# A change to a kernel

A Trainium2 kernel in raw Bass. Each change is traced through the code before it is run; then its result is given, and at the end why.

## The inputs

The reference program's inputs, by name, type and shape:

~~~text
x: float32 [6250, 256]
src: int32 [200000]
dst: int32 [200000]
L0_gnn_w1: float32 [256, 256]
L0_gnn_b1: float32 [256]
L0_gnn_g1: float32 [256]
L0_gnn_bt1: float32 [256]
L0_gnn_wg: float32 [512, 512]
L0_gnn_bg: float32 [512]
L0_gnn_gg: float32 [512]
L0_gnn_btg: float32 [512]
L0_gnn_w2: float32 [256, 512]
L0_gnn_b2: float32 [256]
L0_gnn_g2: float32 [256]
L0_gnn_bt2: float32 [256]
L0_ffn_Wr: float32 [256, 8]
L0_ffn_br: float32 [8]
L0_ffn_W1: float32 [8, 256, 256]
L0_ffn_b1: float32 [8, 256]
L0_ffn_g1: float32 [8, 256]
L0_ffn_be1: float32 [8, 256]
L0_ffn_m1: float32 [8, 256]
L0_ffn_v1: float32 [8, 256]
L0_ffn_W2: float32 [8, 256, 256]
L0_ffn_b2: float32 [8, 256]
L0_ffn_g2: float32 [8, 256]
L0_ffn_be2: float32 [8, 256]
L0_ffn_m2: float32 [8, 256]
L0_ffn_v2: float32 [8, 256]
L0_ffn_Wo: float32 [8, 256, 256]
L0_ffn_bo: float32 [8, 256]
~~~

## The kernel

This version passes the check below. Parts that the changes do not touch are left out, as marked.

~~~python
from contextlib import ExitStack
import numpy as np
import concourse.bass as bass
from concourse import mybir
F32 = mybir.dt.float32
F32R = mybir.dt.float32r
BF16 = mybir.dt.bfloat16
I32 = mybir.dt.int32
ALU = mybir.AluOpType
ACT = mybir.ActivationFunctionType
AXX = mybir.AxisListType.X
P = 128
N = 6250
C = 256
KC = C // P
E = 200000
NE = 8
NT = -(-N // P)
TPC = 7
NCH = NT // TPC
CW = TPC * P
NP = NT * P
TAIL = N - (NT - 1) * P
CUT = 512
# ... lines 25 to 45 stand in the diff
NEG = -1.0e37
SLOT = 32
KSTACK = 2 * SLOT + NE
FAR = 8191
# ... lines 50 to 56 stand in the diff
        self.base = -(-nc.sbuf_base // 64) * 64
        self.top = nc.sbuf_usable_end
    def region(self, *names_sizes):
        at, out = self.base, {}
# ... lines 61 to 65 left out
    def at(self, name, shape, dtype, offset):
        return self.nc.alloc_sbuf_tensor_at(name, shape, dtype, offset=offset)
def build(nc, io):
    ctx = ExitStack()
    with ctx:
        plan = Plan(nc)
        spare = []
        def sem(name):
            return spare.pop() if spare else ctx.enter_context(nc.semaphore(name))
        gates = {}
        def wait(eng, s, value):
            eng.wait_ge(s, value)
            if not isinstance(value, int):
                eng.sem_inc(gates[eng.engine], 1)
        for e, nm in ((nc.tensor, "pe"), (nc.vector, "dve"), (nc.scalar, "act"), (nc.gpsimd, "pool"), (nc.sync, "sp")):
            gates[e.engine] = sem("gate_" + nm)
        ztab = nc.dram_tensor("ztab", (NP, C), F32, kind="Internal").ap()
        res_d = nc.dram_tensor("res_d", (NP, C), F32, kind="Internal").ap()
        runs = nc.dram_tensor("runs", (N + P * WIN, C), F32, kind="Internal").ap()
# ... lines 85 to 91 stand in the diff
        common, free0 = plan.region(*small)
        ident = plan.at("ident", [P, P], F32, common["ident"])
# ... lines 94 to 98 left out
        def sub(base, *names_sizes):
            at, out = base, {}
            for name, size in names_sizes:
                out[name] = at
                at += -(-size // 64) * 64
                assert at <= plan.top, (name, at, plan.top)
            return out
# ... lines 106 to 128 left out
        ps = ctx.enter_context(nc.psum_tensor("ps", [P, 8, 512], F32))
        def banks(b, n):
            return ps[:, b:b + n, :].rearrange("p b n -> p (b n)")
# ... lines 132 to 153 left out
        def windows(eng, tile, dram, s):
            full = dram[0:(P - 1) * WIN].rearrange("(p w) -> p w", w=WIN)
            eng.dma_start(tile[0:112, :], full[0:112, :]).then_inc(s, 16)
            eng.dma_start(tile[112:P - 1, :], full[112:P - 1, :]).then_inc(s, 16)
            eng.dma_start(tile[P - 1:P, 0:LASTW], dram[(P - 1) * WIN:E].rearrange("(a w) -> a w", a=1)).then_inc(s, 16)
        def tile_of(arr, c, t):
            return arr[:, bass.ds(c * TPC + t, 1), :].rearrange("p a n -> p (a n)")
        def layer_stats(dve, arr, c, s_done):
# ... lines 162 to 167 left out
            dve.sem_inc(s_done, 1)
# ... lines 169 to 172 left out
        def pairs(eng, body):
# ... lines 174 to 177 left out
            body(NCH - 2, 1, False)
            body(NCH - 1, 0, False)
        def chunks(eng, body):
# ... lines 181 to 189 stand in the diff
        ring = plan.at("ring", [P, STEPS, C], F32, low["ring"])
        src_i = plan.at("src_i", [P, WIN], I32, places["src"])
        pen = plan.at("pen", [P, WIN], F32, places["pen"])
# ... lines 193 to 199 left out
        zc = plan.at("zc", [P, KC, CW], F32, q["zc"])
        tabc = plan.at("tabc", [P, TPC, C], F32, q["tabc"])
# ... lines 202 to 215 stand in the diff
        stage = plan.at("stage", [P, NG, GRP], I32, p2["stage"])
        tri = plan.at("tri", [P, P], F32, low["tri"])
        ones = plan.at("ones", [P, P], F32, low["ones"])
        cnt = plan.at("cnt", [P, 6, NT], F32, p2["cnt"])
        zr = plan.at("zr", [P, P], BF16, p2["zr"])
        rowi = plan.at("rowi", [1, 2 * P], I32, p2["rowi"])
        rowf = plan.at("rowf", [1, 2 * P], F32, p2["rowf"])
        node_i = plan.at("node_i", [P, NT], I32, p2["node"])
        nodef = plan.at("nodef", [P, NT], F32, p2["nodef"])
# ... lines 225 to 231 stand in the diff
        s_zero, s_idn, s_wh, s_wl, s_sgn = sem("s_zero"), sem("s_idn"), sem("s_wh"), sem("s_wl"), sem("s_sgn")
        s_mv, s_sd, s_h0, s_T, s_hi, s_lo = sem("s_mv"), sem("s_sd"), sem("s_h0"), sem("s_T"), sem("s_hi"), sem("s_lo")
        s_Z, s_zc, s_TT, s_tab, s_zst = sem("s_Z"), sem("s_zc"), sem("s_TT"), sem("s_tab"), sem("s_zst")
        s_xr, s_tfree, s_store, s_late = sem("s_xr"), sem("s_tfree"), sem("s_store"), sem("s_late")
        s_bnd, s_src, s_zts = sem("s_bnd"), sem("s_src"), sem("s_zts")
        s_bnv, s_bsd = sem("s_bnv"), sem("s_bsd")
# ... lines 238 to 244 left out
        def bn_vectors(dve, blocks, gamma, beta, a, c, s_var, s_sqrt, nth):
# ... lines 246 to 248 left out
            dve.sem_inc(s_var, 1)
            dve.wait_ge(s_sqrt, nth)
# ... lines 251 to 257 left out
        def bn_sqrt(act, blocks, s_var, s_sqrt, nth):
            act.wait_ge(s_var, nth)
            act.activation(bsd[:, 0:blocks], bmv[:, 0:blocks, 1], ACT.Sqrt, bias=dv("eps")).then_inc(s_sqrt, 1)
        def rows(dram, c, last):
            return dram[bass.ds(c * CW, CW), :].rearrange("(t p) n -> p t n", p=P)
        with nc.Block() as block:
            @block.sync
            def _(sp):
# ... lines 266 to 269 left out
                def store(c, last):
# ... lines 271 to 307 left out
            def _(pool):
# ... lines 309 to 317 left out
                def body(c, last):
                    xs = x_all[:, bass.ds(c * TPC, TPC), :]
                    wait(pool, s_h0, c + 1)
                    pool.tensor_tensor(xs, xs, h0c[:], ALU.add).then_inc(s_xr, 1)
# ... lines 322 to 332 left out
            def _(act):
# ... lines 334 to 344 left out
                def z_out(c):
                    wait(act, s_zst, c + 1)
                    wait(act, s_zts, 16 * c + 16)
                    for m in range(KC):
                        wait(act, s_Z, 2 * c + m + 1)
                        act.activation(zc[:, m, :], banks(4 + 2 * m, 2)[:, 0:CW], ACT.Identity,
                                       bias=dv("sb1", m), scale=dv("sgn", m)).then_inc(s_zc, 1)
                def keep(c):
                    wait(act, s_TT, c + 1)
                    wait(act, s_tfree, c + 1)
                    act.activation(tabc[:].rearrange("p t n -> p (t n)"), banks(4, 4)[:, 0:TPC * C], ACT.Copy).then_inc(s_tab, 1)
# ... lines 356 to 369 left out
            def _(dve):
# ... lines 371 to 383 left out
                dve.sem_inc(s_sgn, 1)
# ... lines 385 to 397 left out
                def low(c):
                    wait(dve, s_hi, c + 1)
                    dve.tensor_tensor(h0l[:], psk(), h0h[:].bitcast(F32), ALU.subtract).then_inc(s_lo, 1)
                def z_stats(c, last=False):
                    wait(dve, s_zc, 2 * c + 2)
                    for m in range(KC):
                        for j, (a, w) in enumerate(LASTP if last else PIECES):
                            r = dve.bn_stats(bnst[:, m, bass.ds(2 * c + j, 1), :].rearrange("p a n -> p (a n)"), zc[:, m, a:a + w])
                    r.then_inc(s_zst, 1)
                def digits(g):
# ... lines 408 to 418 stand in the diff
                        dve.tensor_scalar(dig_i[:].bitcast(F32), dig_i[:].bitcast(F32), dst0, None, ALU.is_equal, ALU.add,
                                          accum_out=first_len)
# ... lines 421 to 453 left out
            def _(pe):
# ... lines 455 to 478 left out
                with pe.Fori(0, NCH - 1) as c:
                    mm(c)
                    turn(c + 1)
# ... lines 482 to 490 stand in the diff
        zh = plan.at("zh", [P, NT, C], F32R, places["gT"])
        zl = plan.at("zl", [P, NT, C], F32R, places["gT"] + MAT)
# ... lines 493 to 505 left out
        fixi = plan.at("fixi", [P, 1], I32, p2["fixi"])
# ... lines 507 to 537 stand in the diff
                for g in range(NG):
                    for j in range(GRP):
# ... lines 540 to 620 stand in the diff
                sp.wait_ge(s_late, 32)
# ... lines 622 to 748 stand in the diff
                bn_vectors(dve, KC, dv("tmp")[:, 0:2], vec("bt1"), dv("a1"), dv("c1"), s_bnv, s_bsd, 1)
# ... lines 750 to 765 stand in the diff
                dve.tensor_tensor_scan(excl, total, total, 0.0, ALU.add, ALU.bypass)
# ... lines 767 to 781 left out
                dve.tensor_tensor(dv("bgx"), vec("bg"), ps[:, 3, 0:GM], ALU.add).then_inc(s_bgx, 1)
# ... lines 783 to 794 left out
                dve.sem_inc(s_c4, 1)
                dve.wait_ge(s_wah, 1)
                for k in range(KC):
# ... lines 798 to 840 stand in the diff
                for m in range(GM):
                    for k in range(KC):
                        r = pe.matmul(ps[:, 3, m:m + 1], war[:, k, m * P:(m + 1) * P], dv("c1", k), start=k == 0, stop=k == KC - 1)
                r.then_inc(s_bgxp, 1)
# ... lines 845 to 851 stand in the diff
                        if j:
# ... lines 853 to 857 left out
        s_fg, s_fx = sem("s_fg"), sem("s_fx")
        with nc.Block() as block:
            @block.vector
            def _(dve):
# ... lines 862 to 883 left out
                dve.tensor_tensor(fix[:], ps[:, 5, 0:C], fix[:], ALU.max).then_inc(s_p2d, 1)
# ... lines 885 to 920 left out
        with nc.Block() as block:
# ... lines 922 to 928 left out
            def _(pool):
                def body(c, last):
                    wait(pool, s_px, c + 1)
                    for t in range(TPC):
                        pool.indirect_dma_start(gm[:, t, :], None, runs,
                                                bass.IndirectOffsetOnAxis(ap=pos_stage[:, t:t + 1], axis=0)).then_inc(s_gm[t], 16)
# ... lines 935 to 952 left out
            def _(dve):
# ... lines 954 to 958 left out
                def low(c, par):
                    wait(dve, s_mh, c + 1)
                    for k in range(KC):
                        r = dve.scalar_tensor_tensor(out=ml[:, par, k, :], in0=psk()[:, k, :], scalar=dv("a1", k),
                                                     in1=mh[:, par, k, :].bitcast(F32), op0=ALU.mult, op1=ALU.subtract)
                    r.then_inc(s_ml, 1)
# ... lines 965 to 1018 left out
        with nc.Block() as block:
# ... lines 1020 to 1024 left out
            def _(act):
                def body(c, last):
                    for j in range(2):
                        wait(act, s_ul, 2 * c + j + 1)
                        for k in range(GM):
                            r = act.activation(u[:, j, k, :], gT[:, k, bass.ds(c * CW + j * HW, HW)], ACT.Gelu_apprx_tanh,
                                               bias=dv("cg", k), scale=dv("ag", k))
                        r.then_inc(s_u, 1)
                        act.drain()
                        wait(act, s_O, 2 * c + j + 1)
                        act.activation(uh[:, j, 0:2, :], u[:, j, 0:2, :], ACT.Copy).then_inc(s_uh, 1)
# ... lines 1036 to 1039 left out
                def body(c, last):
                    for j in range(2):
                        wait(pool, s_u, 2 * c + j + 1)
                        wait(pool, s_O, 2 * c + j + 1)
                        pool.tensor_copy(uh[:, j, 2:GM, :], u[:, j, 2:GM, :]).then_inc(s_up, 1)
# ... lines 1045 to 1049 left out
                def low(n, j):
                    wait(dve, s_uh, n + 1)
                    wait(dve, s_up, n + 1)
                    dve.tensor_tensor(ul[:, j, :, :], u[:, j, :, :], uh[:, j, :, :].bitcast(F32), ALU.subtract).then_inc(s_ul, 1)
# ... lines 1054 to 1077 left out
                def body(c, last):
                    for j in range(2):
                        wait(pe, s_ul, 2 * c + j + 3)
                        wait(pe, s_oev, 2 * c + j + 1)
                        for m in range(KC):
                            cols = slice(m * P, (m + 1) * P)
                            r = three(pe, ps[:, 2 * j + m, 0:HW],
                                      [((w2h[:, k, cols], w2l[:, k, cols]), (uh[:, j, k, :], ul[:, j, k, :]))
                                       for k in range(GM)], True, True)
                        r.then_inc(s_O, 1)
# ... lines 1088 to 1312 left out
                def low(l, m, hi, lo):
                    dve.wait_ge(s_ev, 4 * l + 2 * m + 2)
                    dve.tensor_tensor(lo[:, m, :], av[:, m, :], hi[:, m, :].bitcast(F32), ALU.subtract).then_inc(s_hl6, 1)
# ... lines 1316 to 1538 left out
    io = {k: nc.dram_tensor("in_" + k, v.shape, I32 if v.dtype.kind == "i" else F32, kind="ExternalInput").ap() for k, v in data.items()}
# ... lines 1540 to 1543 left out
~~~

## The check

Each version is built for the chip and then run in the instruction-level simulator with its race detector on. The run must end, and the outputs must be finite and agree with the reference within bounds. A version can fail by a data race, a semaphore race, a deadlock, NaN or inf, wrong values, a read of memory that it has not written, or a refusal by the build. The simulator fills memory that was never written with NaN and refuses most reads of bytes that still belong to an earlier tile.

## Change 1, to the kernel above

~~~diff
--- before.py
+++ after.py
@@ -25,21 +25,22 @@
 PIECES = ((0, CUT), (CUT, CW - CUT))
 LASTP = ((0, CUT), (CUT, CW - CUT - (NP - N)))
 HW = CW // 2
-GRP = 4
-NG = 11
+GRP = 6
+NG = 7
 STEPS = GRP * NG
-ROUNDS = 35
-REST = 24
+ROUNDS = 37
+REST = 10
 WIN = ROUNDS * STEPS + REST
-PSLOT = STEPS - GRP
-PG = ROUNDS - 1
+NPE = 4
+PSLOT = STEPS - NPE
+PG = ROUNDS - 2
 SLOTS = 7
-NDVE = (NT + 1) // 2
-NACT = NT // 2
+BD = (1, 3, 5)
+BA = (0, 2, 4, 6)
 GM = 4
 LASTW = E - (P - 1) * WIN
-HCOL = 46
-HB = ((0, 10), (10, 19), (19, 28), (28, 37), (37, 46))
+HR = 32
+HCOL = NG * NG
 PIECE = KC * NT * P // 16
 EPS = 1e-5
 BN_EPS = 0.001
@@ -50,7 +51,7 @@
 EW = 3 * KC * C
 PW = EW // 2
 STEPN = NE * (NT // TPC)
-assert NCH * TPC == NT and WIN * P >= E and (P - 1) * WIN < E and PG * HCOL == WIN and PG % 2 == 0 and PG == 4 * NE + 2
+assert NCH * TPC == NT and WIN * P >= E and (P - 1) * WIN < E and HR * HCOL >= WIN and HR == 4 * NE and SLOTS * NG == NT
 class Plan:
     def __init__(self, nc):
         self.nc = nc
@@ -85,7 +86,7 @@
         wsp = nc.dram_tensor("wsp", (NE, P, 2 * EW), F32, kind="Internal").ap()
         zT_d = nc.dram_tensor("zT_d", (P, KC, NP), F32, kind="Internal").ap()
         zs_d = nc.dram_tensor("zs_d", (P, 2, KC, NP), F32, kind="Internal").ap()
-        srcT_d = nc.dram_tensor("srcT_d", (PG, GRP * P), F32, kind="Internal").ap()
+        srcT_d = nc.dram_tensor("srcT_d", (PG, NPE * P), F32, kind="Internal").ap()
         MAT = KC * NP * 4
         small = [("ident", P * 4), ("vecs", 2048), ("stats", 4 * 2 * NCH * 6 * 4), ("fine", 2048),
                  ("pos", NT * 4), ("pos_stage", 64)]
@@ -181,9 +182,9 @@
             with eng.Fori(0, NCH - 1) as c:
                 body(c, False)
             body(NCH - 1, True)
-        places = sub(free0, ("zT", MAT), ("gT", 2 * MAT), ("ring", 0), ("src", WIN * 4), ("pen", WIN * 4), ("oh", SLOTS * GRP * P * 4),
+        places = sub(free0, ("zT", MAT), ("gT", 2 * MAT), ("ring", 0), ("src", WIN * 4), ("pen", WIN * 4), ("oh", SLOTS * NPE * P * 4),
                      ("part", PIECE * 4 + 4096), ("part_hi", PIECE * 4), ("free", 0))
-        low = sub(places["zT"], ("ring", STEPS * C * 4), ("ids", 2 * GRP * P * 4), ("tri", P * 4), ("ones", P * 4))
+        low = sub(places["zT"], ("ring", STEPS * C * 4), ("ids", 2 * NPE * P * 4), ("tri", P * 4), ("ones", P * 4))
         assert low["ones"] + P * 4 <= places["gT"]
         places["ids"] = low["ids"]
         gT = plan.at("gT", [P, GM, NP], F32, places["gT"])
@@ -202,14 +203,14 @@
         w1r = plan.at("w1r", [P, KC, C], F32, q["w1"])
         w1h = plan.at("w1h", [P, KC, C], F32R, q["w1h"])
         w1l = plan.at("w1l", [P, KC, C], F32R, q["w1l"])
-        p2 = sub(places["free"], ("lo16", WIN * 2), ("hi16", WIN * 2), ("oh_lo", 2 * 10 * P * 2), ("oh_hi", 2 * 10 * NT * 2),
+        p2 = sub(places["free"], ("lo16", HR * HCOL * 2), ("hi16", HR * HCOL * 2), ("oh_lo", NG * P * 2), ("oh_hi", NG * NT * 2), ("more", 4 * 1024 + 512),
                  ("io_lo", P * 2), ("io_hi", NT * 2 + 2), ("stage", NG * GRP * 4),
                  ("cnt", 6 * NT * 4), ("zr", P * 2), ("rowi", 2 * P * 4), ("rowf", 2 * P * 4), ("node", NT * 4), ("nodef", NT * 4),
                  ("nodeneg", NT * 4), ("fixi", 64))
-        lo16 = plan.at("lo16", [P, WIN], BF16, p2["lo16"])
-        hi16 = plan.at("hi16", [P, WIN], BF16, p2["hi16"])
-        oh_lo = plan.at("oh_lo", [P, 2, 10, P], BF16, p2["oh_lo"])
-        oh_hi = plan.at("oh_hi", [P, 2, 10, NT], BF16, p2["oh_hi"])
+        lo16 = plan.at("lo16", [P, HR * HCOL], BF16, p2["lo16"])
+        hi16 = plan.at("hi16", [P, HR * HCOL], BF16, p2["hi16"])
+        oh_lo = plan.at("oh_lo", [P, NG, P], BF16, p2["oh_lo"])
+        oh_hi = plan.at("oh_hi", [P, NG, NT], BF16, p2["oh_hi"])
         iota = plan.at("iota_i", [P, P], I32, places["part_hi"])
         io_lo = plan.at("io_lo", [P, P], BF16, p2["io_lo"])
         io_hi = plan.at("io_hi", [P, NT], BF16, p2["io_hi"])
@@ -225,7 +226,7 @@
         nodeneg = plan.at("nodeneg", [P, NT], F32, p2["nodeneg"])
         dst_i = plan.at("dst_i", [P, WIN], I32, places["oh"])
         dig_i = plan.at("dig_i", [P, WIN], I32, low["ring"])
-        assert WIN * 4 <= SLOTS * GRP * P * 4
+        assert WIN * 4 <= SLOTS * NPE * P * 4
         first_len = fine[:, 500:501]
         dst0 = fine[:, 501:502]
         s_x, s_xt, s_vec, s_w1, s_dst = sem("s_x"), sem("s_xt"), sem("s_vec"), sem("s_w1"), sem("s_dst")
@@ -408,11 +409,13 @@
                     if g == 0:
                         dve.tensor_scalar(dig_i[:], dst_i[:], P - 1, None, ALU.bitwise_and)
                         dve.drain()
-                        dve.tensor_copy(lo16[:], dig_i[:])
+                        dve.tensor_copy(lo16[:, 0:WIN], dig_i[:])
+                        dve.memset(lo16[:, WIN:HR * HCOL], 0.0)
                     elif g == 1:
                         dve.tensor_scalar(dig_i[:], dst_i[:], 7, None, ALU.logical_shift_right)
                         dve.drain()
-                        dve.tensor_copy(hi16[:], dig_i[:])
+                        dve.tensor_copy(hi16[:, 0:WIN], dig_i[:])
+                        dve.memset(hi16[:, WIN:HR * HCOL], float(FAR >> 7))
                     else:
                         dve.tensor_copy(dig_i[:].bitcast(F32), dst_i[:])
                         dve.drain()
@@ -482,9 +485,9 @@
                     table(c)
                 mm(NCH - 1)
                 table(NCH - 1)
-        oh = plan.at("oh", [P, SLOTS, 4 * P], F32R, places["oh"])
-        ids = plan.at("ids", [P, 2, 4 * P], F32, places["ids"])
-        srcf = plan.at("srcf", [P, PG * 4], F32, places["part_hi"] + P * 4)
+        oh = plan.at("oh", [P, SLOTS, NPE * P], F32R, places["oh"])
+        ids = plan.at("ids", [P, 2, NPE * P], F32, places["ids"])
+        srcf = plan.at("srcf", [P, PG * NPE], F32, places["part_hi"] + P * 4)
         part = plan.at("part", [P, PIECE], F32, places["part"])
         part_hi = plan.at("part_hi", [P, PIECE], F32R, places["part_hi"])
         srcTs = plan.at("srcTs", [P, 2, P], F32, places["part"])
@@ -507,31 +510,34 @@
         s_g = [sem(f"s_g{k}") for k in range(NG)]
         s_st = [sem(f"s_st{k}") for k in range(NG)]
         s_zr = [sem(f"s_zr{k}") for k in range(NCH)]
-        s_ids = [sem(f"s_ids{k}") for k in range(2)]
         s_zs = [sem(f"s_zs{k}") for k in range(3)]
-        s_ch, s_stage, s_oh, s_cnt = sem("s_ch"), sem("s_stage"), sem("s_oh"), sem("s_cnt")
-        s_ohd, s_oha, s_ohf, s_ab, s_pe = sem("s_ohd"), sem("s_oha"), sem("s_ohf"), sem("s_ab"), sem("s_pe")
+        s_ids, s_ch, s_stage, s_oh, s_cnt = sem("s_ids"), sem("s_ch"), sem("s_stage"), sem("s_oh"), sem("s_cnt")
+        s_ohd, s_oha, s_ohf, s_ab, s_pe, s_acc0 = sem("s_ohd"), sem("s_oha"), sem("s_ohf"), sem("s_ab"), sem("s_pe"), sem("s_acc0")
         s_zh, s_zl, s_srcf, s_srcT, s_srcS, s_srcD = sem("s_zh"), sem("s_zl"), sem("s_srcf"), sem("s_srcT"), sem("s_srcS"), sem("s_srcD")
         s_row, s_c1, s_c2, s_c3, s_c4, s_c5, s_c6, s_c7, s_p2d = (sem(f"s_c{k}_") for k in range(9))
         s_wa, s_wd, s_bgx, s_bgxp, s_wah, s_wal, s_A, s_aev = (sem("s2_" + k) for k in "wa wd bgx bgxp wah wal A aev".split())
         s_part, s_xh, s_xl, s_xs = sem("s_part"), sem("s_xhi"), sem("s_xlo"), sem("s_xst")
         NHALF = 2 * NCH
+        ND, NA = NG * len(BD), NG * len(BA)
         def run_rows(step, n):
             return runs[N:, :].rearrange("(p w) n -> p (w n)", w=WIN)[:, bass.ds(step * C, n * C)]
-        def two_rounds(eng, body):
-            body(0, 0, 1, None)
+        def rounds(eng, body):
+            body(0, 0, (0, True))
+            body(1, 1, (0, True))
+            with eng.Fori(1, NE) as q:
+                with eng.Fori(0, 2) as h:
+                    body(2 * q + h, h, (q, True))
             with eng.Fori(0, NE) as q:
-                body(2 * q + 1, 1, q + 1, (q, 0, True))
-                body(2 * q + 2, 0, q + 2, (q, 1, True))
-            with eng.Fori(0, NE) as q:
-                body(2 * q + 2 * NE + 1, 1, q + NE + 1, (q, 0, False))
-                body(2 * q + 2 * NE + 2, 0, q + NE + 2, (q, 1, False))
-            body(PG - 1, 1, PG // 2, None)
-        def nth_piece(piece):
-            q, half, weights = piece
-            return 2 * q + half + (0 if weights else 2 * NE)
+                with eng.Fori(0, 2) as h:
+                    body(2 * q + h + 2 * NE, h, (q, False))
+            for i in range(HR, PG):
+                body(i, i % 2, None)
         def zflat(a):
             return zs_d[:, a, :, :].rearrange("p k n -> p (k n)")
+        def gathered(i, g):
+            if g < NG - 1:
+                return 16 * GRP * i + 16 * GRP
+            return 16 * (GRP - NPE) * i + 16 * GRP if not isinstance(i, int) or i <= PG else 16 * (GRP - NPE) * PG + 32 * GRP
         with nc.Block() as block:
             @block.gpsimd
             def _(pool):
@@ -540,81 +546,94 @@
                         k = g * GRP + j
                         pool.indirect_dma_start(ring[:, k, :], None, ztab,
                                                 bass.IndirectOffsetOnAxis(ap=src_i[:, k:k + 1], axis=0)).then_inc(s_g[g], 16)
-                def gather(i, g):
+                def gather(i, g, n):
                     pool.wait_ge(s_st[g], 16 * i)
-                    pool.wait_ge(s_ch, STEPS * i - STEPS + GRP * (g + 1) + 1)
-                    wait(pool, s_stage, (NG - 1) * i - (NG - 1) + g + 1)
-                    for j in range(GRP):
+                    if g < NG - 1:
+                        pool.wait_ge(s_ch, STEPS * i - STEPS + GRP * (g + 1) + 1)
+                    else:
+                        pool.wait_ge(s_ch, STEPS * i + 1)
+                    wait(pool, s_stage, NG * i - NG + g + 1)
+                    for j in range(n):
                         pool.indirect_dma_start(ring[:, g * GRP + j, :], None, ztab,
                                                 bass.IndirectOffsetOnAxis(ap=stage[:, g, j:j + 1], axis=0)).then_inc(s_g[g], 16)
-                with pool.Fori(1, ROUNDS) as i:
-                    for g in range(NG - 1):
-                        gather(i, g)
-                for g in range(REST // GRP):
-                    gather(ROUNDS, g)
+                with pool.Fori(1, PG + 1) as i:
+                    for g in range(NG):
+                        gather(i, g, GRP if g < NG - 1 else GRP - NPE)
+                for g in range(NG):
+                    gather(PG + 1, g, GRP)
+                gather(ROUNDS, 0, GRP)
+                gather(ROUNDS, 1, REST - GRP)
             @block.scalar
             def _(act):
-                def index(i, g):
-                    wait(act, s_ch, STEPS * i - STEPS + GRP * (g + 1))
-                    act.activation(stage[:, g, :], src_i[:, bass.ds(STEPS * i + g * GRP, GRP)], ACT.Copy).then_inc(s_stage, 1)
-                def result(i, par):
+                def index(i, g, n=GRP):
+                    wait(act, s_ch, STEPS * i - STEPS + GRP * g + GRP)
+                    if isinstance(g, int):
+                        act.activation(stage[:, g, 0:n], src_i[:, bass.ds(STEPS * i + g * GRP, n)], ACT.Copy).then_inc(s_stage, 1)
+                    else:
+                        act.activation(stage[:, bass.ds(g, 1), :], src_i[:, bass.ds(STEPS * i + g * GRP, GRP)].unsqueeze(1), ACT.Copy
+                                       ).then_inc(s_stage, 1)
+                def result(i, h):
                     act.wait_ge(s_st[NG - 1], 16 * i)
-                    act.wait_ge(s_ch, STEPS * i + GRP)
-                    wait(act, s_ohf, NT * i)
-                    act.activation(ring[:, PSLOT:STEPS, :].rearrange("p s n -> p (s n)"), banks(2 + 2 * par, 2),
-                                   ACT.Copy).then_inc(s_pe, 1)
-                def distance(i, par, nth, n):
-                    if n == 0:
-                        wait(act, s_ids[par], 16 * nth)
-                    b = 2 * n + 1
-                    if b >= SLOTS or not isinstance(i, int) or i:
-                        wait(act, s_ohf, NT * i + b - SLOTS + 1)
-                    act.activation(oh[:, b % SLOTS, :], ids[:, par, :], ACT.Abs, bias=nodeneg[:, b:b + 1]).then_inc(s_ab, 1)
-                def one_hot(i, n):
-                    b = 2 * n + 1
-                    wait(act, s_ab, NACT * i + n + 1)
-                    act.activation(oh[:, b % SLOTS, :], oh[:, b % SLOTS, :].bitcast(F32), ACT.Relu, bias=ones[:, 0:1],
-                                   scale=-1.0).then_inc(s_oha, 1)
-                def high(piece):
-                    wait(act, s_part, 16 * nth_piece(piece) + 16)
-                    n = PW if piece[2] else PIECE
+                    act.wait_ge(s_ch, STEPS * i + 1)
+                    wait(act, s_acc0, i)
+                    act.activation(ring[:, PSLOT:STEPS, :].rearrange("p s n -> p (s n)"),
+                                   ps[:, bass.ds(2 * h + 2, 2), :].rearrange("p b n -> p (b n)"), ACT.Copy).then_inc(s_pe, 1)
+                def distance(i, h, g, v):
+                    wait(act, s_ohf, NT * i + SLOTS * g + v + 1)
+                    act.activation(oh[:, v, :], ids[:, bass.ds(h, 1), :].rearrange("p a n -> p (a n)"), ACT.Abs,
+                                   bias=nodeneg[:, bass.ds(SLOTS * g + v, 1)]).then_inc(s_ab, 1)
+                def one_hot(i, g, j, v):
+                    wait(act, s_ab, NA * i + len(BA) * g + j + 1)
+                    act.activation(oh[:, v, :], oh[:, v, :].bitcast(F32), ACT.Relu, bias=ones[:, 0:1], scale=-1.0).then_inc(s_oha, 1)
+                def high(i, weights):
+                    wait(act, s_part, 16 * i + 16)
+                    n = PW if weights else PIECE
                     act.activation(part_hi[:, 0:n], part[:, 0:n], ACT.Copy).then_inc(s_xh, 1)
-                def body(i, par, nth, piece):
-                    for g in range(NG - 1):
+                def hots(i, h, g):
+                    distance(i, h, g, BA[0])
+                    for j in range(1, len(BA)):
+                        distance(i, h, g, BA[j])
+                        one_hot(i, g, j - 1, BA[j - 1])
+                    one_hot(i, g, len(BA) - 1, BA[-1])
+                def body(i, h, piece):
+                    wait(act, s_ids, 16 * i + 16)
+                    hots(i, h, 0)
+                    index(i + 1, 0)
+                    if not (isinstance(i, int) and i == 0):
+                        result(i, h)
+                    if piece is not None:
+                        high(i, piece[1])
+                    with act.Fori(1, NG) as g:
+                        hots(i, h, g)
                         index(i + 1, g)
-                        if g == 0 and not (isinstance(i, int) and i == 0):
-                            result(i, 1 - par)
-                        for n in range(NACT * g // (NG - 1), NACT * (g + 1) // (NG - 1)):
-                            distance(i, par, nth, n)
-                            if n:
-                                one_hot(i, n - 1)
-                        if g == 4 and piece is not None:
-                            high(piece)
-                    one_hot(i, NACT - 1)
                 bn_sqrt(act, KC, s_bnv, s_bsd, 1)
                 act.wait_ge(s_srcT, 1)
                 act.activation(srcTs[:, 0, :], ps[:, 6, 0:P], ACT.Copy)
-                act.activation(srcTs[0:PG * 4 - P, 1, :], ps[0:PG * 4 - P, 6, P:2 * P], ACT.Copy).then_inc(s_srcS, 1)
+                act.activation(srcTs[0:PG * NPE - P, 1, :], ps[0:PG * NPE - P, 6, P:2 * P], ACT.Copy).then_inc(s_srcS, 1)
                 for c in range(NCH):
                     act.wait_ge(s_zr[c], 16)
                     act.activation(zh[:, c * TPC:(c + 1) * TPC, :], zl[:, c * TPC:(c + 1) * TPC, :].bitcast(F32), ACT.Copy).then_inc(s_zh, 1)
-                two_rounds(act, body)
+                rounds(act, body)
                 def sums(j):
                     for m in range(GM):
                         act.wait_ge(s_A, GM * j + m + 1)
                         act.activation(gT[:, m, j * HW:(j + 1) * HW], ps[:, 4 + m, 0:HW], ACT.Identity, bias=dv("bgx", m)).then_inc(s_aev, 1)
-                index(ROUNDS, 0)
-                result(ROUNDS - 1, 1)
+                result(PG, PG % 2)
+                index(PG + 1, 0)
                 act.wait_ge(s_wa, 32)
                 act.wait_ge(s_wd, 1)
                 for k in range(KC):
                     r = act.activation(wah[:, k, :], war[:, k, :], ACT.Copy, scale=dv("a1", k))
                 r.then_inc(s_wah, 1)
-                index(ROUNDS, 1)
+                index(PG + 1, 1)
                 act.wait_ge(s_bgx, 1)
                 for j in range(NHALF):
-                    if 2 + j < REST // GRP:
-                        index(ROUNDS, 2 + j)
+                    if 2 + j < NG:
+                        index(PG + 1, 2 + j)
+                    elif 2 + j - NG == 0:
+                        index(ROUNDS, 0)
+                    elif 2 + j - NG == 1:
+                        index(ROUNDS, 1, REST - GRP)
                     sums(j)
             @block.sync
             def _(sp):
@@ -622,127 +641,138 @@
                 for c in range(NCH):
                     sp.dma_start(zl[:, c * TPC:(c + 1) * TPC, :].bitcast(F32), rows(ztab, c, False)).then_inc(s_zr[c], 16)
                 sp.wait_ge(s_srcS, 1)
-                for b, n in ((0, P), (1, PG * 4 - P)):
+                for b, n in ((0, P), (1, PG * NPE - P)):
                     sp.dma_start(srcT_d.rearrange("g (s w) -> (g s) w", w=P)[b * P:b * P + n, :], srcTs[0:n, b, :]).then_inc(s_srcD, 16)
                 sp.wait_ge(s_srcD, 32)
-                def columns(i, par):
-                    sp.dma_start(ids[:, par, :], srcT_d[bass.ds(i, 1), :].rearrange("a n -> (a n)").partition_broadcast(P)).then_inc(s_ids[par], 16)
-                def store(i, g):
-                    wait(sp, s_ch, STEPS * i + GRP * (g + 1))
-                    sp.dma_start(run_rows(STEPS * i + g * GRP, GRP),
-                                 ring[:, g * GRP:(g + 1) * GRP, :].rearrange("p s n -> p (s n)")).then_inc(s_st[g], 16)
-                def fetch(piece):
-                    q, half, weights = piece
-                    n = nth_piece(piece)
-                    if isinstance(q, int):
-                        sp.wait_ge(s_xs, 32 * n)
-                    else:
-                        wait(sp, s_xs, 32 * n)
+                def columns(i, h):
+                    sp.dma_start(ids[:, bass.ds(h, 1), :].rearrange("p a n -> p (a n)"),
+                                 srcT_d[bass.ds(i, 1), :].rearrange("a n -> (a n)").partition_broadcast(P)).then_inc(s_ids, 16)
+                def store(i, g, n=GRP):
+                    wait(sp, s_ch, STEPS * i + g * GRP + n)
+                    sp.dma_start(run_rows(STEPS * i + g * GRP, n),
+                                 ring[:, g * GRP:g * GRP + n, :].rearrange("p s n -> p (s n)")).then_inc(s_st[g], 16)
+                def fetch(i, q, h, weights):
+                    if not (isinstance(i, int) and i == 0):
+                        wait(sp, s_xs, 32 * i)
                     if weights:
-                        sp.dma_start(part[:, 0:PW], io["Wx"][bass.ds(q, 1), :, half * PW:(half + 1) * PW].rearrange("a p n -> (a p) n")
+                        sp.dma_start(part[:, 0:PW], io["Wx"][bass.ds(q, 1), :, bass.ds(h * PW, PW)].rearrange("a p n -> (a p) n")
                                      ).then_inc(s_part, 16)
                     else:
-                        sp.dma_start(part[:], zT_d.rearrange("p k n -> p (k n)")[:, bass.ds(2 * PIECE * q + half * PIECE, PIECE)]).then_inc(s_part, 16)
-                def keep(piece):
-                    q, half, weights = piece
-                    wait(sp, s_xl, nth_piece(piece) + 1)
+                        sp.dma_start(part[:], zT_d.rearrange("p k n -> p (k n)")[:, bass.ds(2 * PIECE * q + h * PIECE, PIECE)]
+                                     ).then_inc(s_part, 16)
+                def keep(i, q, h, weights):
+                    wait(sp, s_xl, i + 1)
                     for a, t in ((0, part_hi[:].bitcast(F32)), (1, part[:])):
                         if weights:
-                            sp.dma_start(wsp[bass.ds(q, 1), :, a * EW + half * PW:a * EW + (half + 1) * PW].rearrange("a p n -> (a p) n"),
+                            sp.dma_start(wsp[bass.ds(q, 1), :, bass.ds(a * EW + h * PW, PW)].rearrange("a p n -> (a p) n"),
                                          t[:, 0:PW]).then_inc(s_xs, 16)
                         else:
-                            sp.dma_start(zflat(a)[:, bass.ds(2 * PIECE * q + half * PIECE, PIECE)], t).then_inc(s_xs, 16)
-                def body(i, par, nth, piece):
-                    if not (isinstance(i, int) and i == 0):
-                        wait(sp, s_ohd, NDVE * i)
-                        wait(sp, s_oha, NACT * i)
+                            sp.dma_start(zflat(a)[:, bass.ds(2 * PIECE * q + h * PIECE, PIECE)], t).then_inc(s_xs, 16)
+                def body(i, h, piece):
+                    first = isinstance(i, int) and i == 0
                     if not (isinstance(i, int) and i == PG - 1):
-                        columns(i + 1, 1 - par)
+                        wait(sp, s_ids, 16 * i + 16)
+                        if not first:
+                            wait(sp, s_ohd, ND * i)
+                            wait(sp, s_oha, NA * i)
+                        columns(i + 1, 1 - h)
                     if piece is not None:
-                        fetch(piece)
+                        fetch(i, piece[0], h, piece[1])
                     for g in range(NG):
                         store(i, g)
-                        if g == 7 and piece is not None:
-                            keep(piece)
+                        if g == 4 and piece is not None:
+                            keep(i, piece[0], h, piece[1])
                 columns(0, 0)
                 with nc.allow_non_contiguous_dma(reason="127 single elements, once"):
                     sp.dma_start(rowi[0:1, 0:P - 1], bass.AP(io["dst"].tensor, WIN - 1, [[0, 1], [WIN, P - 1]])).then_inc(s_row, 16)
                     sp.dma_start(rowi[0:1, P:2 * P - 1], bass.AP(io["dst"].tensor, WIN, [[0, 1], [WIN, P - 1]])).then_inc(s_row, 16)
-                two_rounds(sp, body)
+                rounds(sp, body)
                 def half(j):
                     if j >= 3:
                         sp.wait_ge(s_A, GM * (j - 2))
                     sp.dma_start(zs[:, j % 3, :, :, :].rearrange("p a k n -> p (a k) n").bitcast(F32),
                                  zs_d[:, :, :, j * HW:(j + 1) * HW].rearrange("p a k n -> p (a k) n")).then_inc(s_zs[j % 3], 16)
-                sp.wait_ge(s_xs, 32 * 4 * NE)
+                sp.wait_ge(s_xs, 32 * HR)
+                sp.wait_ge(s_acc0, PG)
                 sp.wait_ge(s_c2, 1)
                 sp.dma_start(war[:], io["wgT"][:, 0:KC, :]).then_inc(s_wa, 16)
                 sp.dma_start(wbq[:], io["wgT"][:, KC:2 * KC, :]).then_inc(s_wa, 16)
                 for j in range(3):
                     half(j)
                 for g in range(NG):
-                    store(ROUNDS - 1, g)
-                    if 3 + g < NHALF:
-                        half(3 + g)
-                for g in range(REST // GRP):
-                    store(ROUNDS, g)
+                    store(PG, g)
                 for g in range(NG):
-                    sp.wait_ge(s_st[g], 16 * (ROUNDS + (1 if g < REST // GRP else 0)))
+                    store(PG + 1, g)
+                    half(3 + g)
+                store(ROUNDS, 0)
+                half(NG + 3)
+                store(ROUNDS, 1, REST - GRP)
+                for j in range(NG + 4, NHALF):
+                    half(j)
+                for g in range(NG):
+                    sp.wait_ge(s_st[g], 16 * (ROUNDS + (1 if g < 2 else 0)))
             @block.vector
             def _(dve):
                 def chain(i, k):
-                    fixed = isinstance(i, int)
                     g = k // GRP
                     if k % GRP == 0:
-                        if g == NG - 1 and not (fixed and i == 0):
-                            wait(dve, s_pe, i)
-                        else:
-                            wait(dve, s_g[g], 16 * GRP * i + 16 * GRP)
-                    if not (fixed and STEPS * i + k == 0):
+                        part_group = isinstance(i, int) and i == ROUNDS and g == 1
+                        wait(dve, s_g[g], gathered(i, g) - (16 * (2 * GRP - REST) if part_group else 0))
+                    if k == PSLOT and not (isinstance(i, int) and (i == 0 or i > PG)):
+                        wait(dve, s_pe, i)
+                    if not (isinstance(i, int) and STEPS * i + k == 0):
                         wait(dve, s_ch, STEPS * i + k)
-                    before = k - 1 if k else (0 if fixed and i == 0 else STEPS - 1)
+                    before = k - 1 if k else (0 if isinstance(i, int) and i == 0 else STEPS - 1)
                     dve.scalar_tensor_tensor(out=ring[:, k, :], in0=ring[:, before, :],
                                              scalar=pen[:, bass.ds(STEPS * i + k, 1)], in1=ring[:, k, :],
                                              op0=ALU.add, op1=ALU.max).then_inc(s_ch, 1)
-                def one_hot(i, par, nth, n):
-                    b = 2 * n
-                    if n == 0:
-                        wait(dve, s_ids[par], 16 * nth)
-                    if b >= SLOTS or not isinstance(i, int) or i:
-                        wait(dve, s_ohf, NT * i + b - SLOTS + 1)
-                    dve.tensor_tensor(oh[:, b % SLOTS, :], ids[:, par, :], nodef[:, b:b + 1].to_broadcast([P, 4 * P]),
-                                      ALU.is_equal).then_inc(s_ohd, 1)
-                def digit_hots(i, j):
-                    a, n = HB[j][0], HB[j][1] - HB[j][0]
-                    if j >= 2 or not (isinstance(i, int) and i == 0):
-                        wait(dve, s_cnt, len(HB) * i + max(j - 1, 0))
-                    at = HCOL * i + a
-                    dve.tensor_tensor(oh_lo[:, j % 2, 0:n, :], lo16[:, bass.ds(at, n)].unsqueeze(2).to_broadcast([P, n, P]),
-                                      io_lo[:].unsqueeze(1).to_broadcast([P, n, P]), ALU.is_equal)
-                    dve.tensor_tensor(oh_hi[:, j % 2, 0:n, :], hi16[:, bass.ds(at, n)].unsqueeze(2).to_broadcast([P, n, NT]),
-                                      io_hi[:].unsqueeze(1).to_broadcast([P, n, NT]), ALU.is_equal).then_inc(s_oh, 1)
-                def low(piece):
-                    wait(dve, s_xh, nth_piece(piece) + 1)
-                    n = PW if piece[2] else PIECE
+                def one_hot(i, h, g, v):
+                    wait(dve, s_ohf, NT * i + SLOTS * g + v + 1)
+                    dve.tensor_tensor(oh[:, v, :], ids[:, bass.ds(h, 1), :].rearrange("p a n -> p (a n)"),
+                                      nodef[:, SLOTS * g + v:SLOTS * g + v + 1].to_broadcast([P, NPE * P]), ALU.is_equal).then_inc(s_ohd, 1)
+                def low_hots(i, g):
+                    wait(dve, s_cnt, NG * i + g + 1)
+                    at = HCOL * i + g * NG
+                    dve.tensor_tensor(oh_lo[:], lo16[:, bass.ds(at, NG)].unsqueeze(2).to_broadcast([P, NG, P]),
+                                      io_lo[:].unsqueeze(1).to_broadcast([P, NG, P]), ALU.is_equal)
+                def high_hots(i, g):
+                    at = HCOL * i + g * NG
+                    dve.tensor_tensor(oh_hi[:], hi16[:, bass.ds(at, NG)].unsqueeze(2).to_broadcast([P, NG, NT]),
+                                      io_hi[:].unsqueeze(1).to_broadcast([P, NG, NT]), ALU.is_equal).then_inc(s_oh, 1)
+                def low(i, weights):
+                    wait(dve, s_xh, i + 1)
+                    n = PW if weights else PIECE
                     dve.tensor_tensor(part[:, 0:n], part[:, 0:n], part_hi[:, 0:n].bitcast(F32), ALU.subtract).then_inc(s_xl, 1)
                 def row_low(c):
                     dve.wait_ge(s_zh, c + 1)
                     dve.tensor_tensor(zl[:, c * TPC:(c + 1) * TPC, :], zl[:, c * TPC:(c + 1) * TPC, :].bitcast(F32),
                                       zh[:, c * TPC:(c + 1) * TPC, :].bitcast(F32), ALU.subtract).then_inc(s_zl, 1)
-                def body(i, par, nth, piece):
+                def body(i, h, piece):
                     first = isinstance(i, int) and i == 0
-                    for k in range(STEPS):
+                    wait(dve, s_ids, 16 * i + 16)
+                    for g in range(NG):
+                        k = g * GRP
+                        if first:
+                            row_low(g)
                         chain(i, k)
-                        for n in range(NDVE * k // STEPS, NDVE * (k + 1) // STEPS):
-                            one_hot(i, par, nth, n)
-                        if k % 9 == 4 and k // 9 < len(HB):
-                            digit_hots(i, k // 9)
-                        if first and k % 4 == 0 and k // 4 < NCH:
-                            row_low(k // 4)
-                        if k == 24 and piece is not None:
-                            low(piece)
-                dve.tensor_copy(srcf[:].rearrange("p (g s) -> p g s", s=4),
+                        one_hot(i, h, g, BD[0])
+                        chain(i, k + 1)
+                        one_hot(i, h, g, BD[1])
+                        chain(i, k + 2)
+                        one_hot(i, h, g, BD[2])
+                        chain(i, k + 3)
+                        if piece is not None:
+                            low_hots(i, g)
+                        chain(i, k + 4)
+                        if piece is not None:
+                            high_hots(i, g)
+                        chain(i, k + 5)
+                        if g == 3 and piece is not None:
+                            low(i, piece[1])
+                dve.tensor_copy(srcf[:].rearrange("p (g s) -> p g s", s=NPE),
                                 src_i[:, STEPS:STEPS * (PG + 1)].rearrange("p (g s) -> p g s", s=STEPS)[:, :, PSLOT:STEPS]).then_inc(s_srcf, 1)
+                dve.memset(oh_lo[:], 0.0)
+                dve.memset(oh_hi[:], 0.0).then_inc(s_oh, 1)
                 dve.tensor_copy(nodef[:], node_i[:])
                 dve.tensor_copy(io_lo[:], iota[:])
                 dve.tensor_copy(io_hi[:], iota[:, 0:NT])
@@ -750,16 +780,18 @@
                 dve.tensor_scalar(nodeneg[:], nodef[:], -1.0, None, ALU.mult)
                 dve.drain()
                 dve.sem_inc(s_bnd, 1)
-                two_rounds(dve, body)
+                rounds(dve, body)
                 count, total, excl, end, has, node = (cnt[:, j, :] for j in range(6))
+                for k in range(GRP):
+                    chain(PG, k)
                 dve.wait_ge(s_c1, 1)
                 dve.tensor_copy(count, ps[:, 0, 0:NT]).then_inc(s_c2, 1)
                 dve.tensor_copy(node, node_i[:])
                 dve.drain()
                 dve.tensor_scalar(has, count, 0.5, None, ALU.is_ge)
                 dve.drain()
-                for k in range(4):
-                    chain(ROUNDS - 1, k)
+                for k in range(GRP, STEPS):
+                    chain(PG, k)
                 dve.wait_ge(s_c3, 1)
                 dve.tensor_copy(total, ps[:, 2, 0:NT])
                 dve.drain()
@@ -798,43 +830,60 @@
                     r = dve.scalar_tensor_tensor(out=wal[:, k, :], in0=war[:, k, :], scalar=dv("a1", k), in1=wah[:, k, :].bitcast(F32),
                                                  op0=ALU.mult, op1=ALU.subtract)
                 r.then_inc(s_wal, 1)
-                for k in range(4, STEPS):
-                    chain(ROUNDS - 1, k)
+                for k in range(STEPS):
+                    chain(PG + 1, k)
                 for k in range(REST):
                     chain(ROUNDS, k)
             @block.tensor
             def _(pe):
-                def counts(i, j):
-                    wait(pe, s_oh, len(HB) * i + j + 1)
-                    for n in range(HB[j][1] - HB[j][0]):
-                        r = pe.matmul(ps[:, 0, 0:NT], oh_lo[:, j % 2, n, :], oh_hi[:, j % 2, n, :], start=False, stop=False, skip_group_check=True)
+                def counts(t):
+                    wait(pe, s_oh, t + 1)
+                    for n in range(NG):
+                        r = pe.matmul(ps[:, 0, 0:NT], oh_lo[:, n, :], oh_hi[:, n, :], start=False, stop=False, skip_group_check=True)
                     r.then_inc(s_cnt, 1)
-                def body(i, par, nth, piece):
-                    fixed = isinstance(i, int)
-                    if not (fixed and i < 2):
+                def picked(i, par, counted, first):
+                    two = (4, 2)[par]
+                    if not first:
                         wait(pe, s_pe, i - 1)
-                    for b in range(NT):
-                        if b % 2 == 0:
-                            wait(pe, s_ohd, NDVE * i + b // 2 + 1)
-                        else:
-                            wait(pe, s_oha, NACT * i + b // 2 + 1)
-                        if fixed and i == 0 and b % TPC == 0:
-                            pe.wait_ge(s_zl, b // TPC + 1)
-                        for s in range(4):
-                            o = ps[:, 2 + 2 * par + s // 2, s % 2 * C:(s % 2 + 1) * C]
-                            hot = oh[:, b % SLOTS, s * P:(s + 1) * P]
-                            pe.matmul(o, hot, zh[:, b, :], start=b == 0 and s % 2 == 0, stop=False, skip_group_check=True)
-                            r = pe.matmul(o, hot, zl[:, b, :], start=False, stop=b == NT - 1, skip_group_check=True)
-                        r.then_inc(s_ohf, 1)
-                        if b % 10 == 4:
-                            counts(i, b // 10)
+                    for b in (two, two + 1):
+                        pe.matmul(ps[:, b, :], zr[:], zr[:, 0:1].to_broadcast([P, 512]), start=True, stop=False, skip_group_check=True)
+                    with pe.Fori(0, NG) as g:
+                        if isinstance(i, int) and i == 0:
+                            wait(pe, s_zl, g + 1)
+                        if counted:
+                            counts(NG * i + g)
+                        for v in range(SLOTS):
+                            if v in BD:
+                                wait(pe, s_ohd, ND * i + len(BD) * g + BD.index(v) + 1)
+                            else:
+                                wait(pe, s_oha, NA * i + len(BA) * g + BA.index(v) + 1)
+                            block_h = zh[:, bass.ds(SLOTS * g + v, 1), :].rearrange("p a n -> p (a n)")
+                            block_l = zl[:, bass.ds(SLOTS * g + v, 1), :].rearrange("p a n -> p (a n)")
+                            for s in range(NPE):
+                                o = ps[:, two + s // 2, s % 2 * C:(s % 2 + 1) * C]
+                                hot = oh[:, v, s * P:(s + 1) * P]
+                                pe.matmul(o, hot, block_h, start=False, stop=False, skip_group_check=True)
+                                r = pe.matmul(o, hot, block_l, start=False, stop=False, skip_group_check=True)
+                            r.then_inc(s_ohf, 1)
+                    for b in (two, two + 1):
+                        r = pe.matmul(ps[:, b, :], zr[:], zr[:, 0:1].to_broadcast([P, 512]), start=False, stop=True, skip_group_check=True)
+                    r.then_inc(s_acc0, 1)
                 pe.wait_ge(s_srcf, 1)
                 pe.transpose(ps[:, 6, 0:P], srcf[:, 0:P], ident[:])
-                pe.transpose(ps[0:PG * 4 - P, 6, P:2 * P], srcf[:, P:PG * 4], ident[:]).then_inc(s_srcT, 1)
+                pe.transpose(ps[0:PG * NPE - P, 6, P:2 * P], srcf[:, P:PG * NPE], ident[:]).then_inc(s_srcT, 1)
                 pe.matmul(ps[:, 0, 0:NT], zr[:], zr[:, 0:NT], start=True, stop=False, skip_group_check=True)
-                two_rounds(pe, body)
+                pe.sem_inc(s_ohf, SLOTS)
+                picked(0, 0, True, True)
+                picked(1, 1, True, True)
+                with pe.Fori(1, HR // 2) as q:
+                    picked(2 * q, 0, True, False)
+                    picked(2 * q + 1, 1, True, False)
+                counts(NG * HR)
                 pe.matmul(ps[:, 0, 0:NT], zr[:], zr[:, 0:NT], start=False, stop=True, skip_group_check=True).then_inc(s_c1, 1)
+                for i in range(HR, PG):
+                    picked(i, i % 2, False, False)
                 pe.wait_ge(s_c2, 1)
+                pe.wait_ge(s_pe, PG)
                 pe.matmul(ps[:, 1, 0:NT], tri[:], cnt[:, 0, :], start=True, stop=True)
                 pe.matmul(ps[:, 2, 0:NT], ones[:], cnt[:, 0, :], start=True, stop=True).then_inc(s_c3, 1)
                 pe.wait_ge(s_wa, 32)
@@ -845,7 +894,6 @@
                 pe.wait_ge(s_c4, 1)
                 pe.matmul(ps[:, 3, 0:2 * P], ones[0:1, :], rowf[0:1, :], start=True, stop=True)
                 pe.wait_ge(s_wal, 1)
-                pe.wait_ge(s_pe, ROUNDS - 1)
                 for j in range(NHALF):
                     pe.wait_ge(s_zs[j % 3], 16 * (j // 3 + 1))
                     for m in range(GM):
~~~

### Trace

1. Hunks in order.
 - Constants: GRP 6, NG 7, STEPS 42, ROUNDS 37, REST 10, NPE 4, PSLOT 38, PG 35, HR 32, HCOL 49; BD/BA split the seven `oh` slots between VectorE and ScalarE.
 - The assert changes, `srcT_d` and `low` are resized; `p2` gets new `oh_lo`/`oh_hi` sizes and a "more" pad.
 - `digits` pads `lo16`/`hi16` to 1568 columns.
 - `oh`, `ids`, `srcf` use NPE.
 - `s_ids` becomes one semaphore, `s_acc0` is new, and `rounds` replaces `two_rounds`.
 - Pool: new `gather` waits. ScalarE: `body` begins with `hots`. Sync: `columns`, `fetch`, `keep` and the tail. VectorE: `chain`, `low_hots`, `high_hots`. TensorE: `counts`, `picked`, zero matmuls on banks 2-5; the `s_pe` wait moves up.

2. Constants: 37*42+10 = 1564 = WIN, 32*49 = 1568 >= 1564, 7*7 = 49 = NT. `rounds` gives i = 0, 1, 2..15, 16..31, 32..34, which is 35 = PG trips. Space in `p2`: `oh_lo` + `oh_hi` were 5120+1984 bytes; they are now 1792+704, plus 4608 for "more": 7104 both times. `lo16` takes 3136 rounded to 64 both times, and `stage` 192. No growth.

3. Gather counts. Round 0 gives 96 per group. Rounds 1..35 give 96 for groups 0-5 and 32 for group 6. `gathered(36, 6)` = 32*35+192 = 1312 = 96+1120+96. Round 37 group 1: 96*38-32 leaves four copies, 64, matching REST-GRP. Group 6 of round 36 overwrites slot 41, which `chain(36,0)` reads; `pool.wait_ge(s_ch, STEPS * i + 1)` covers that.

4. Can one `s_ids` confuse two loads? Sync does `wait(sp, s_ids, 16 * i + 16)` before `columns(i + 1, 1 - h)`, so one load is in flight at a time. Buffer reuse waits `s_ohd` 21i and `s_oha` 28i, which matches 3*7 and 4*7 per round. That closes it.

5. PSUM banks. `picked(i, par)` uses bank 4 for even i and 2 for odd; `result(i, h)` reads 2h+2: i=1 reads 4, written by `picked(0)`; i=2 reads 2, written by `picked(1)`; i=35 reads 4, written by `picked(34)`. `s_acc0` reaches i after `picked(i-1)`, and `s_pe` >= i-1 frees the bank. The opening zero matmul with start=True covers all 512 columns, so later start=False matmuls add to zeros, as the Trainium skill's PSUM page describes for the written bits.

6. `oh` slots. `pe.sem_inc(s_ohf, SLOTS)` preloads 7, so a wait for 49i+7g+v+1 means block b-7 has finished. For i=0, g=0 the waits 1..7 are met by the preload alone, which carries no order from VectorE.

7. Digit hots. The memsets raise `s_oh` to 1, and `counts(0)` consumes zeros. `low_hots(i,g)` waits `s_cnt` 7i+g+1, and `counts(t)` waits t+1. The last, `counts(224)`, waits 225 = 1+224. Balanced.

8. Deadlock, middle round: PE group g needs hots from VectorE group g-1; VectorE group g needs PE group g-1 up to v=5; ScalarE `hots(i,h,g)` follows `index(i+1,g-1)`, needing chain group g-1, and waits `s_ohf` for PE group g-1 up to v=6. No cycle. Tail: `half(3+g)` follows `store(36,g)`, needing `index(36,g)`, issued before `sums(g-2)`; `sums(j)` needs half(j), hence index(36,j-3), issued earlier. `half(10)` follows `store(37,0)`, needing index(37,0) at j=5. Final `s_st` is 37 stores, plus one for g<2. It drains.

9. ScalarE's new start of a round. The removed `body` ran `index(i + 1, g)` first; for i=0, g=0 it waited `s_ch` >= 4, and only then `distance`. The new order is `wait(act, s_ids, 16 * i + 16)`, `hots(i, h, 0)`, `index(i + 1, 0)`. So the first `distance(0, 0, 0, 0)` runs without an `s_ch` wait. It reads `bias=nodeneg[:, bass.ds(SLOTS * g + v, 1)]`.

10. Who writes `nodeneg`, and does another wait order it? VectorE writes it in this block: `dve.tensor_scalar(nodeneg[:], nodef[:], -1.0, None, ALU.mult)`, then a drain and `dve.sem_inc(s_bnd, 1)`. That follows the `s_srcf` increment and the `bn_vectors` call. The waits ScalarE passes before `distance`:
 - `bn_sqrt` waits `s_bnv`, which VectorE raises inside `bn_vectors`, before the `nodeneg` write.
 - `s_srcT` comes from TensorE after `s_srcf`, also before the write.
 - `s_zr[c]` are Sync loads of `ztab`, without VectorE.
 - `s_ids` 16 is from `columns(0, 0)`, behind `s_srcD`, `s_srcS`, `s_srcT`, `s_srcf`: again before.
 - `s_ohf` 1 is the `pe.sem_inc` preload, after the transposes and the bank 0 zero matmul.
 None descends from the `nodeneg` write. The ScalarE, Sync, Pool and pre-round TensorE lines of this block are printed, and none waits `s_bnd`.

11. Formerly the `s_ch` count closed it: `chain(0,0..3)` follow the drain on VectorE, so `s_ch` >= 4 implied `nodeneg` was written. Now `s_ch` first appears in `index(1, 0)`, after four `distance` calls of group 0 have read four columns of `nodeneg`. The Trainium skill's overview says engines run in parallel and are ordered only by semaphores. VectorE's few operations probably end before ScalarE's seven `zh` copies, but likely timing is no order.

12. `part_hi` beside `iota`/`srcf`: `high(0)` follows `index(1,0)`, so `s_ch` 6 covers both. `nodef` is read by VectorE itself, so no cross-engine gap there.

13. Ranking. Counts, banks and the tail balance. What remains is the lost edge from the VectorE write of `nodeneg` to ScalarE's first `distance` reads, present on every schedule as an unordered pair. Values would probably be right in simulated time, so the race detector is expected to report a data race first. A NaN bias would need ScalarE to overtake, which is unlikely.

Verdict before the run: it fails with a data race (chance of passing: 8 in 100).

### Result

The version failed with a data race.

~~~text
RaceCondition: Single-core race (core 0)
READ(nodeneg_84) without proper synchronization with prior op WRITE(nodeneg_84) which is DVE instruction #254, but this READ is only synchronized with DVE instructions through #245.
Prior Instruction I-3073 : DVE TensorScalarPtr out=[dt.float32@nodeneg_84_set:[[49, 128], [1, 49]]] in=[dt.float32@nodef_83_set:[[49, 128], [1, 49]], -1] op0=AluOpType.mult reverse0=False op1=AluOpType.bypass reverse1=False apply_transpose=False is_tensor_scalar_addr=False is_scalar_tensor_tensor=False is_tensor_tensor_scan=False negate_second_output=False 
Current Instruction I-1439 : ACT Activation wait:S[s_ohf]>=1 out=[dt.float32r@oh_905_set:[[3584, 128], [1, 512]]] in=[dt.float32@ids_906_set:[[1024, 128], [1, 512]], dt.float32@nodeneg_84_set:[[49, 128], [1, 1]], 1, 0] func=ActivationFunctionType.Abs  update:S[s_ab]++1
~~~

## Trying a fix

Steps 9 to 11 found this fault: the READ is `distance(0, 0, 0, 0)` on ACT, waiting only `s_ohf` >= 1. Its order reaches DVE #245, while the `nodeneg` write is #254. The write must precede the `s_srcf` increment, which ACT inherits through `s_srcT`.

~~~diff
--- before.py
+++ after.py
@@ -770,13 +770,15 @@
                         if g == 3 and piece is not None:
                             low(i, piece[1])
+                dve.tensor_copy(nodef[:], node_i[:])
+                dve.drain()
+                dve.tensor_scalar(nodeneg[:], nodef[:], -1.0, None, ALU.mult)
+                dve.drain()
                 dve.tensor_copy(srcf[:].rearrange("p (g s) -> p g s", s=NPE),
                                 src_i[:, STEPS:STEPS * (PG + 1)].rearrange("p (g s) -> p g s", s=STEPS)[:, :, PSLOT:STEPS]).then_inc(s_srcf, 1)
                 dve.memset(oh_lo[:], 0.0)
                 dve.memset(oh_hi[:], 0.0).then_inc(s_oh, 1)
-                dve.tensor_copy(nodef[:], node_i[:])
                 dve.tensor_copy(io_lo[:], iota[:])
                 dve.tensor_copy(io_hi[:], iota[:, 0:NT])
                 bn_vectors(dve, KC, dv("tmp")[:, 0:2], vec("bt1"), dv("a1"), dv("c1"), s_bnv, s_bsd, 1)
-                dve.tensor_scalar(nodeneg[:], nodef[:], -1.0, None, ALU.mult)
                 dve.drain()
                 dve.sem_inc(s_bnd, 1)
~~~

Two drains put both node writes before the `srcf` copy. Its increment passes through the TensorE transposes to `s_srcT`, which ScalarE waits before any `distance`. No semaphore, count or space changes, and `s_bnd` is still raised in its old place. `node_i` was already read here with no wait after the `srcf` copy, so reading it earlier should be safe. The main risk is a second fault in the new rounds that the early stop hid. Chance of passing: 77 in 100.

The patched version passed the check.

The pass confirms that the `nodeneg` order was missing; nothing was run on a chip. The patch cures it. "The write must precede the `s_srcf` increment" is false: a ScalarE wait that only this raise of `s_bnd`, after the write, can satisfy would supply the edge too; whether left-out lines also raise `s_bnd` earlier, and so what count it must wait for, is not shown. The chosen place also puts both node writes ahead of the TensorE transposes and the `srcT_d` stores, which did not need them. The change's new round order stays whole.

## Why change 1 failed

The deciding rule, that engines meet only through semaphores, is in the Trainium skill's overview. Before change 1, ScalarE ran `index(i + 1, g)` first, and its first `s_ch` wait came after the write and drain on VectorE. A chip lacks the order too and could read stale biases; how often was not run.

The trace in hindsight. Steps 9 to 11 decided it, and the result settles their doubt.

Step 6 is false in "carries no order from VectorE": the preload follows `pe.wait_ge(s_srcf, 1)`, so it carries VectorE's order up to the `srcf` copy. In the failing version that falls short of `nodeneg`; in the patched version it includes it.

Step 8 is false in "PE group g needs hots from VectorE group g-1": `s_ohd` is awaited to ND*i+3g+index+1, so group g; only `counts` uses group g-1. "VectorE group g needs PE group g-1 up to v=5" falls short too: `low_hots(i, g)` waits `s_cnt` 7i+g+1, which `counts` raises at the head of PE group g, after all of PE group g-1. Its freedom from cycles still holds, and its tail counts recount correctly.

The counts in steps 2 to 5 and 7 also recount.

To carry over. When work is reordered at the start of an engine's loop, list for each constant table it reads which earlier wait ordered the write, and whether the first iteration still passes that wait, or another one ordered after the write, before its first read. Of other engines' work, a preload carries only what the engine that raised it had already waited for.
